# A change to a kernel

A Trainium2 kernel in raw Bass for eight cores. Each change is traced through the code before it is run; then its result is given, and at the end why.

## The inputs

From the reference program:

~~~python
kernel_name = 'mk_adaln_d1_jaxref_r8_9c6698'
~~~

The reference program's inputs, by name, type and shape, before any split over the cores:

~~~text
L0_attn_x: float32 [8, 1024, 128]
L0_attn_W_qk: float32 [128, 1024]
L0_attn_b_qk: float32 [1024]
L0_attn_W_v: float32 [128, 512]
L0_attn_b_v: float32 [512]
L0_attn_W_out: float32 [512, 128]
L0_attn_b_out: float32 [128]
L0_attn_ln_gamma: float32 [128]
L0_attn_ln_beta: float32 [128]
L0_ffn_W_lin: float32 [128, 128]
L0_ffn_b_lin: float32 [128]
L0_ffn_gate_w: float32 [8, 128]
L0_ffn_left: float32 [8, 128, 4]
L0_ffn_right: float32 [8, 4, 128]
L0_c: float32 [8, 128]
L0_wmod: float32 [128, 768]
~~~

## The kernel

This version passes the check below. Parts that the changes do not touch are left out, as marked.

~~~python
from contextlib import ExitStack
import concourse.bass as bass
from concourse import mybir
ALU = mybir.AluOpType
ACT = mybir.ActivationFunctionType
AX = mybir.AxisListType.X
F32 = mybir.dt.float32
F32R = mybir.dt.float32r
U32 = mybir.dt.uint32
I32 = mybir.dt.int32
P = 128
BANK = 512
# ... lines 13 to 19 left out
STAGES = 8
def wait(eng, sem, value):
    if value > 0:
        eng.wait_ge(sem, value)
class Steps:
    def __init__(self, eng, sem):
        self.eng, self.sem, self.n = eng, sem, 0
    def did(self, instruction):
        self.n += 1
        return instruction.then_inc(self.sem, 1)
    def settle(self, n=None):
        self.eng.wait_ge(self.sem, self.n if n is None else n)
def build_adaln(nc, x, w_qk, b_qk, w_v, b_v, w_out, vectors, w_fused, right, c_col, wmod, out):
    S, D = x.shape
    H, DH = 8, w_v.shape[1] // 8
    E, R, _ = right.shape
    PAIRS = H // 2
    HALVES = S // BANK
    JT = S // P
    IT = BANK // P
    ER = E * R
    MODS = wmod.shape[1] // D
    SCALE = DH ** -0.5
    FW = D + E + ER
    SA, CA, GA, SB, CB, GB = range(MODS)
    UNITS = [(0, 0), (0, 1)] + [(p, 0) for p in range(1, PAIRS)] + [(p, 1) for p in range(1, PAIRS)]
    NU = len(UNITS)
    LAST = NU - 1
    STEPS = NU * JT
    GROUPS = STEPS // 2
    FINISHED = [max(n for n, (_, half) in enumerate(UNITS) if half == q) for q in range(HALVES)]
    FIRST = [min(n for n, (_, half) in enumerate(UNITS) if half == q) for q in range(HALVES)]
# ... lines 52 to 55 left out
    LATER = [(1, 0), (1, 1), (1, 2), (2, 0), (2, 1), (2, 2), (3, 0), (3, 1), (3, 2), (1, 3), (2, 3), (3, 3)]
    EARLY = 2
    BETWEEN = {3: 4, 5: 5, 7: 6, 9: 7, 13: 9, 17: 10, 21: 11}
    BEHIND = {0: 2, 1: 3, 11: 8}
    assert D == P and 2 * DH == P and JT == 2 * IT and ER * IT == P and HALVES == 2
    with ExitStack() as ctx:
        def sb(name, shape, dt=F32):
            return ctx.enter_context(nc.sbuf_tensor(name, shape, dt))
        def sem(name):
            return ctx.enter_context(nc.semaphore(name))
# ... lines 66 to 73 stand in the diff
        late_den = ps_misc[:, 0:2 * IT]
# ... lines 75 to 87 stand in the diff
            n, i = divmod(r, JT)
            return n, ROW_ORDER[i]
        def h2_bank(q, i):
            return ps_misc[:, i * 2 * P:(i + 1) * 2 * P] if q == 0 else f_banks[1][i][:, 0:2 * P]
        def y_tile(q, k):
            return psum[:, 1 + q, k * P:(k + 1) * P]
        def tiles_at(q):
            return slice(q * IT, (q + 1) * IT)
        x_sb = sb("x_sb", [P, JT, D])
        xn = sb("xn", [P, JT, D])
        h_hi, h_lo = sb("h_hi", [P, S], F32R), sb("h_lo", [P, S], F32R)
        W = H * P + H * DH
        w_stage = sb("w_stage", [P, W])
        w_hi, w_lo = sb("w_hi", [P, W], F32R), sb("w_lo", [P, W], F32R)
        bqk_sb, bias_k, bias_q = sb("bqk_sb", [P, H]), sb("bias_k", [P, PAIRS]), sb("bias_q", [P, PAIRS])
        k_hi, k_lo = sb("k_hi", [P, PAIRS, S], F32R), sb("k_lo", [P, PAIRS, S], F32R)
        q_hi, q_lo = sb("q_hi", [P, PAIRS, S], F32R), sb("q_lo", [P, PAIRS, S], F32R)
# ... lines 105 to 109 left out
        firsts = [probs[4 + k // 2][:, k % 2 * BANK:(k % 2 + 1) * BANK] for k in range(4 + EARLY)]
# ... lines 111 to 119 left out
        wo_sb = sb("wo_sb", [P, PAIRS, D])
        ident = sb("ident", [P, P])
        ones = sb("ones", [P, DH])
        cT, sig = sb("cT", [P, 1]), sb("sig", [P, 1])
        wmod_sb = sb("wmod_sb", [P, MODS * D])
        modT = sb("modT", [P, MODS])
        gate_t = sb("gate_t", [P, 2])
        vecs = sb("vecs", [P, 4])
        y_bias = sb("y_bias", [P, 1])
        bv_sb = sb("bv_sb", [P, PAIRS])
# ... lines 130 to 148 left out
        norm_x = [Norm(f"norm_x{q}", IT) for q in range(HALVES)]
        norm_y = [Norm(f"norm_y{q}", IT) for q in range(HALVES)]
        norm_2 = [Norm(f"norm_2{q}", IT) for q in range(HALVES)]
        class FeedForward:
            def __init__(self, q):
                def take(n, *shape, dt=F32):
                    return sb(f"{n}_{q}", [P, *shape], dt)[:]
# ... lines 156 to 158 left out
                else:
                    self.yn, self.x2, self.x2b = (as_tiles(w_stage[:, i * BANK:(i + 1) * BANK]) for i in range(3))
                    self.h2T = xn[:, 0:IT, :].rearrange("p t d -> p (t d)")
# ... lines 162 to 170 left out
        def tokens_at(q):
            return slice(q * BANK, (q + 1) * BANK)
        x_landed = [sem(f"x_landed{i}") for i in range(2)]
        c_landed, wmod_landed, wmod2_landed, wqk_landed, wv_landed, bias_landed, wo_landed, wf_landed, right_landed, vecs_landed, wrest_landed = (
            sem(n) for n in ("c_landed", "wmod_landed", "wmod2_landed", "wqk_landed", "wv_landed", "bias_landed", "wo_landed", "wf_landed", "right_landed",
                             "vecs_landed", "wrest_landed"))
# ... lines 177 to 184 stand in the diff
        first_hi_made = [sem(f"first_hi_made{k}") for k in range(4)]
        full_made, first_lo_made, qk_mm, hi_made, lo_made = (sem(n) for n in ("full_made", "first_lo_made", "qk_mm", "hi_made", "lo_made"))
        first_m_made = [sem(f"first_m_made{i}") for i in range(2)]
        m_landed = [sem(f"m_landed{i}") for i in range(2)]
        rows_mm, rows_max, mx_made, max_turned, mT_made = (sem(n) for n in (
            "rows_mm", "rows_max", "mx_made", "max_turned", "mT_made"))
        cols_mm, exp_done, weighed, summed, late_summed = (sem(n) for n in (
            "cols_mm", "exp_done", "weighed", "summed", "late_summed"))
        den_mm, den_copied, rden_made, o_copied, o_made, out_mm, y_added, dve_own = (sem(n) for n in (
            "den_mm", "den_copied", "rden_made", "o_copied", "o_made", "out_mm", "y_added", "dve_own"))
        y_rest_made, shift_mm, y_turned, x2_made, x2b_made, xn2_made, h2_turned, h2_made, fused_mm, fused_read = (sem(n) for n in (
            "y_rest_made", "shift_mm", "y_turned", "x2_made", "x2b_made", "xn2_made", "h2_turned", "h2_made", "fused_mm", "fused_read"))
        logits_made, router_exp_made, tw_made, tw_turned, twT_made, lora_mm, part_made, early_made, out_made, stored = (sem(n) for n in (
# ... lines 198 to 200 left out
        W_PARTS = [slice(0, 2 * P), slice(H * P, W), slice(2 * P, H * P)]
        FIRST_MODS = slice(0, GA * D)
        LAST_MODS = slice(GA * D, MODS * D)
        def half_at(q, i):
            return slice((2 * q + i) * 2 * P, (2 * q + i + 1) * 2 * P)
        def head_rows(head):
            return slice(head * DH, (head + 1) * DH)
# ... lines 208 to 216 left out
        def stage_pairs(engine, at, landed):
            to, of = (w[:, at].rearrange("p (g n) -> p g n", n=2 * P) for w in (w_stage, w_qk))
            for here, there, n in ((0, DH, P), (P, 0, DH), (P + DH, 3 * DH, DH)):
                engine.dma_start(to[:, :, here:here + n], of[:, :, there:there + n]).then_inc(landed, 16)
        def qk_at(p, k):
            return k + 1 if p == 0 else 5 + LATER.index((p, k))
        def later(p, k):
            return LATER.index((p, k)) + 1
# ... lines 225 to 227 left out
            n, t = divmod(j, JT)
            return (late_summed, t - POOL_LAST) if n == LAST and t > POOL_LAST else (summed, n * (JT - 1) + max(t, 1))
        block = ctx.enter_context(nc.Block())
        @block.sync
        def _(sp):
            sp.dma_start(x_sb[:, tiles_at(0), :], x_tiles[:, tiles_at(0), :]).then_inc(x_landed[0], 16)
# ... lines 234 to 245 stand in the diff
                sp.dma_start(right_bd[k * ER:(k + 1) * ER, k, :], right.rearrange("e r o -> (e r) o")).then_inc(right_landed, 16)
            def maxima(n):
                wait(sp, mT_made, n)
                wait(sp, cols_mm, (n - 1) * JT)
                wait(sp, rows_zeroed, 2)
                for head in range(2):
                    sp.dma_start(m_rows[n % 2][head * DH:head * DH + 1, :].rearrange("o (t n) -> o t n", n=P).bitcast(F32),
                                 mT[n % 2][head * IT:(head + 1) * IT, :].bitcast(F32)).then_inc(m_landed[n % 2], 16)
            def store(q):
                for i in range(2):
                    wait(sp, *((early_made, 1) if q == 0 else (out_made, 2 + i * 2)))
                    at = slice(q * IT + i * 2, q * IT + i * 2 + 2)
                    sp.dma_start(out_tiles[:, at, :], ff[q].x2b[:, i * 2:i * 2 + 2, :]).then_inc(stored, 16)
# ... lines 259 to 262 left out
            sp.wait_ge(stored, 16 * 2 * HALVES)
        @block.gpsimd
        def _(pool):
            G = nc.gpsimd
            own = Steps(pool, pool_own)
            own.did(G.memset(ident[:], 0.0))
            own.settle()
            G.affine_select(out=ident[:], in_=ident[:], compare_op=ALU.not_equal, fill=1.0, base=0,
# ... lines 271 to 279 left out
            def weights_low(i):
                at = W_PARTS[i]
                wait(pool, w_hi_made, i + 1)
                G.tensor_tensor(w_lo[:, at], w_stage[:, at], w_hi[:, at].bitcast(F32), ALU.subtract).then_inc(w_lo_made, 1)
            def first_low(i):
                p, k = (0, i) if i < 4 else LATER[i - 4]
                wait(pool, full_made, i + 1)
# ... lines 287 to 298 stand in the diff
                first_low(i)
            G.iota(iota_u[:], pattern=[[0, IT], [1, E]], base=0, channel_multiplier=0)
            def normalize(n):
                wait(pool, o_copied, n + 1)
                wait(pool, rden_made, (n + 1) * IT)
                wait(pool, out_mm, n)
                G.tensor_tensor(oT[:], o_sb[:], rden[:], ALU.mult).then_inc(o_made, 1)
            def residual(i):
                q, part = divmod(i, 3)
# ... lines 308 to 315 stand in the diff
                    own.did(G.tensor_tensor(res[:, at, :], res[:, at, :], x_sb[:, at, :], ALU.add))
                else:
                    own.settle()
                    G.tensor_tensor(res[:, at, :], res[:, at, :], over_tiles(bc[:, 2, :]), ALU.add).then_inc(res_made, 1)
            def add_bias(q):
                wait(pool, x2_made, (q + 1) * IT)
                wait(pool, bc_used, 2)
                G.tensor_tensor(ff[q].x2b, ff[q].x2, over_tiles(bc[:, 4, :]), ALU.add).then_inc(x2b_made, 1)
            def sum_step(n, t):
# ... lines 325 to 331 left out
                G.tensor_tensor(total, so_far, probs[(n * JT + t) % RING][:], ALU.add).then_inc(summed, 1)
# ... lines 333 to 343 left out
            G.tensor_tensor(ff[0].x2b, ff[0].x2b, ff[0].yn, ALU.add).then_inc(early_made, 1)
        @block.scalar
        def _(act):
            A = nc.scalar
            act.dma_start(cT[:], c_col).then_inc(c_landed, 16)
            stage_pairs(act, W_PARTS[0], wqk_landed)
            act.dma_start(bqk_sb[:], b_qk).then_inc(bias_landed, 16)
            act.wait_ge(ident_made, 1)
# ... lines 352 to 360 stand in the diff
                wait(act, mod_made, 1)
                for i in range(2):
                    wait(act, x_turned, 2 * q + i + 1)
                    A.activation(h_hi[:, half_at(q, i)], x_bank(q, i), ACT.Identity, scale=modT[:, CA:CA + 1], bias=modT[:, SA:SA + 1]).then_inc(h_hi_made, 1)
            def first_high(k):
                wait(act, qk_mm, qk_at(0, k))
                A.activation(high(0, k), qk_bank(0, k), ACT.Identity, bias=bias(0, k)).then_inc(first_hi_made[k], 1)
            def full(i):
                p, k = (0, i) if i < 4 else LATER[i - 4]
                wait(act, qk_mm, qk_at(p, k))
                if i == 1:
                    wait(act, first_hi_made[1], 1)
                A.activation(firsts[i], qk_bank(p, k), ACT.Identity, bias=bias(p, k)).then_inc(full_made, 1)
            def make_high(i):
                p, k = LATER[i]
                wait(act, qk_mm, qk_at(p, k))
                A.activation(high(p, k), qk_bank(p, k), ACT.Identity, bias=bias(p, k)).then_inc(hi_made, 1)
            def v_copy(j):
                wait(act, v_mm, j + 1)
                A.copy(v[:, j, :], v_bank(j)).then_inc(v_made, 1)
            def factors_copy(i):
                wait(act, bc_turned, i + 1)
                some = slice(0, IT) if i == 0 else slice(IT, N_COLS)
                A.copy(bc[:, some, :], as_tiles(ps_misc[:, 0:(some.stop - some.start) * D])).then_inc(bc_made, 1)
            def o_copy(n):
                wait(act, weighed, (n + 1) * JT)
                wait(act, o_made, n)
                A.copy(o_sb[:], ps_o).then_inc(o_copied, 1)
            def den_copy(n):
                wait(act, den_mm, n + 1)
                wait(act, rden_made, n * IT)
                A.copy(den_sb[:], ps_misc).then_inc(den_copied, 1)
            def h2_copy(q, i):
                wait(act, h2_turned, 2 if q == 0 else i + 3)
                A.copy(ff[q].h2T[:, i * 2 * P:(i + 1) * 2 * P], h2_bank(q, i)).then_inc(h2_made, 1)
            def router_exp(q):
                wait(act, logits_made, q + 1)
                A.activation(ff[q].ex, ff[q].lg, ACT.Exp).then_inc(router_exp_made, 1)
            def weighted_copy(q):
                wait(act, tw_turned, q + 1)
                A.copy(ff[q].twT, tw_bank).then_inc(twT_made, 1)
            def exp_step(j):
                if j >= RING:
                    wait(act, weighed, j - RING + 1)
                    wait(act, *sums_before(j - RING))
                elif j >= 4:
# ... lines 407 to 440 stand in the diff
            for g in range(GROUPS):
# ... lines 442 to 447 stand in the diff
                if n >= 1 and part == 0:
                    o_copy(n - 1)
                    den_copy(n - 1)
                if g in BETWEEN:
                    make_high(BETWEEN[g])
                if (n, part) in ((2, 3), (3, 3)):
                    factors_copy(n - 2)
                if g in BEHIND:
                    make_high(BEHIND[g])
# ... lines 457 to 459 left out
            def output_part():
                wait(act, lora_mm, 2)
                wait(act, fused_read, IT)
                for t in range(IT):
                    A.activation(ff[0].yn[:, t, :], as_tiles(lora_bank(0, t // 2))[:, t % 2, :], ACT.Identity,
# ... lines 465 to 467 left out
            A.copy(ff[1].yn, as_tiles(psum[:, 2, :])).then_inc(y_rest_made, 1)
# ... lines 469 to 476 left out
        def _(dve):
            V = nc.vector
            own = Steps(dve, dve_own)
            def moments(norm, tiles, first=0, n=IT):
                for k in range(n):
                    own.did(V.bn_stats(norm.st[:, first + k, :], tiles[:, k, :]))
            def inverse_std_psum(norm, stage):
                ve, rs, rt, first, second = (small[:, i * IT:(i + 1) * IT] for i in range(5))
# ... lines 485 to 498 left out
                elif stage == 5:
                    for factor, (a, _) in zip((first, second), RSQRT_FACTORS):
                        own.did(V.scalar_tensor_tensor(out=factor, in0=rt, scalar=a, in1=norm.rt[:], op0=ALU.add, op1=ALU.mult))
                else:
                    factor, (_, b) = ((first, second)[stage - 6], RSQRT_FACTORS[stage - 6])
                    own.did(V.scalar_tensor_tensor(out=norm.rs[:], in0=factor, scalar=b, in1=norm.rs[:], op0=ALU.add, op1=ALU.mult))
                norm.last = own.n
            def inverse_std(norm, stage):
                own.settle(norm.last if stage else None)
                if stage == 0:
                    for k in range(norm.tiles):
                        own.did(V.bn_aggr(norm.mv[:, k, :], norm.st[:, k, :]))
                elif stage == 1:
                    own.did(V.tensor_scalar(norm.ve[:], norm.mv[:, :, 1], LN_EPS, None, ALU.add))
                elif stage == 2:
                    own.did(V.tensor_scalar(norm.rs[:].bitcast(I32), norm.ve[:].bitcast(I32), -0.5, RSQRT_BITS, ALU.mult, ALU.add))
                elif stage == 3:
                    own.did(V.tensor_tensor(norm.rt[:], norm.rs[:], norm.rs[:], ALU.mult))
                elif stage == 4:
                    own.did(V.scalar_tensor_tensor(out=norm.rt[:], in0=norm.rt[:], scalar=RSQRT_UNIT, in1=norm.ve[:], op0=ALU.mult, op1=ALU.mult))
                elif stage == 5:
                    for factor, (a, _) in zip((norm.ve, norm.rt), RSQRT_FACTORS):
                        own.did(V.scalar_tensor_tensor(out=factor[:], in0=norm.rt[:], scalar=a, in1=norm.rt[:], op0=ALU.add, op1=ALU.mult))
                else:
                    factor, (_, b) = ((norm.ve, norm.rt)[stage - 6], RSQRT_FACTORS[stage - 6])
# ... lines 524 to 541 stand in the diff
                    dve.wait_ge(silu_exp, 1)
                    own.did(V.tensor_scalar(sig[:], sig[:], 1.0, None, ALU.add))
                if stage == 4:
                    own.did(V.reciprocal(sig[:], sig[:]))
# ... lines 546 to 559 stand in the diff
                    wait(dve, h_hi_made, 2 * q + i + 1)
                    V.tensor_scalar(h_raw[:, half_at(q, i)], x_bank(q, i), modT[:, CA:CA + 1], modT[:, SA:SA + 1], ALU.mult, ALU.add).then_inc(h_made, 1)
            def first_high(k):
                wait(dve, qk_mm, qk_at(0, k))
                V.tensor_scalar(high(0, k), qk_bank(0, k), bias(0, k), None, ALU.add).then_inc(first_hi_made[k], 1)
            def gates(stage):
                mods, gate, col = ([tile[:, m:m + 1] for m in range(n)] for tile, n in ((modT, MODS), (gate_t, 2), (cols, N_COLS)))
                own.settle()
                if stage == 0:
                    own.did(V.tensor_scalar(mods[CB], mods[CB], 1.0, None, ALU.add))
                    for i, m in enumerate((GA, GB)):
                        own.did(V.tensor_scalar(gate[i], mods[m], -1.0, None, ALU.mult))
                if stage == 1:
                    for i, m in enumerate((GA, GB)):
                        own.did(V.tensor_tensor(gate[i], gate[i], mods[m], ALU.max))
                        own.did(V.tensor_scalar(mods[m], mods[m], 0.0, 2.0, ALU.is_ge, ALU.mult))
                if stage == 2:
                    for i, m in enumerate((GA, GB)):
                        own.did(V.tensor_scalar(gate[i], gate[i], GATE_FLOOR, None, ALU.max))
                        own.did(V.tensor_scalar(mods[m], mods[m], -1.0, None, ALU.add))
                if stage == 3:
                    for i, m in enumerate((GA, GB)):
# ... lines 582 to 588 left out
                if stage == 5:
                    V.tensor_scalar(col[2], col[2], RSQRT2, None, ALU.mult).then_inc(cols_made, 1)
            def gated_weights():
                dve.wait_ge(bc_made, 2)
# ... lines 593 to 597 left out
                V.tensor_tensor(rightb[:], right_bd[:], over_tiles(bc[:, 3, :]), ALU.mult).then_inc(bc_used, 1)
            def scaled_weights():
# ... lines 600 to 603 left out
                V.tensor_scalar(wfb[:], wfb[:], modT[:, CB:CB + 1], None, ALU.mult).then_inc(bc_used, 1)
            def make_low(i):
                p, k = LATER[i]
                wait(dve, hi_made, i + 1)
                V.scalar_tensor_tensor(out=low(p, k), in0=qk_bank(p, k), scalar=bias(p, k), in1=high(p, k).bitcast(F32),
                                       op0=ALU.add, op1=ALU.subtract).then_inc(lo_made, 1)
# ... lines 610 to 619 left out
            def max_rows(n):
                wait(dve, max_turned, n + 1)
                wait(dve, m_landed[n % 2], m_at(n - 2))
                V.tensor_copy(mT[n % 2][:], ps_misc[0:2 * IT, 0:P]).then_inc(mT_made, 1)
# ... lines 624 to 629 left out
            def normalize(n):
# ... lines 631 to 633 left out
                V.tensor_tensor(oT[:], o_sb[:], rden[:], ALU.mult).then_inc(o_made, 1)
            def add_y(n):
# ... lines 636 to 639 left out
                if n == FIRST[half]:
                    V.tensor_scalar(y, ps_misc, y_bias[:], None, ALU.add).then_inc(y_added, 1)
                else:
                    V.tensor_tensor(y, ps_misc, y, ALU.add).then_inc(y_added, 1)
            def late_sum(t, at):
# ... lines 645 to 647 left out
                V.tensor_tensor(total[:, at], total[:, at], probs[j % RING][:, at], ALU.add).then_inc(late_summed, 1)
# ... lines 649 to 663 left out
            def y_norm(q):
                c, norm = ff[q], norm_y[q]
# ... lines 666 to 672 left out
                wait(dve, res_made, q + 1)
                for i in range(IT + 1):
                    if i < IT:
                        V.scalar_tensor_tensor(out=x2_at(q, i), in0=y_at(q, i), scalar=norm.rs[:, i:i + 1],
                                               in1=res[:, q * IT + i, :], op0=ALU.mult, op1=ALU.add).then_inc(x2_made, 1)
# ... lines 678 to 680 left out
            def x2_norm(q):
                c, norm = ff[q], norm_2[q]
                for stage in range(STAGES):
                    (inverse_std_psum if q == 0 else inverse_std)(norm, stage)
                    if 1 <= stage <= IT:
                        k = stage - 1
                        V.tensor_scalar(c.yn[:, k, :], x2_at(q, k), norm.mv[:, k, 0:1], None, ALU.subtract).then_inc(xn2_made, 1)
# ... lines 688 to 695 left out
            def read_linear(q, t):
# ... lines 697 to 699 left out
                V.scalar_tensor_tensor(out=c.x2b[:, t, :], in0=f_tile(f_banks[q][i], k)[:, 0:D], scalar=norm_2[q].rs[:, t:t + 1],
                                       in1=c.x2b[:, t, :], op0=ALU.mult, op1=ALU.add).then_inc(fused_read, 1)
# ... lines 702 to 708 left out
            def route(q):
# ... lines 710 to 719 left out
                own.did(V.tensor_tensor(c.sel0, c.sel0, c.ex, ALU.mult))
                chosen = own.n
                own.did(V.tensor_reduce(c.rsm, c.ex, AX, ALU.add))
                own.settle(chosen)
                V.tensor_tensor(c.tw.rearrange("p (t e r) -> p t e r", t=IT, r=R), c.lt[:, :, E:E + ER].rearrange("p t (e r) -> p t e r", r=R),
                                c.sel0.unsqueeze(3).broadcast_to([P, IT, E, R]), ALU.mult).then_inc(tw_made, 1)
# ... lines 726 to 730 left out
            def output(i):
                q, c = 1, ff[1]
                own.settle()
                wait(dve, lora_mm, i + 3)
                wait(dve, fused_read, (q + 1) * IT)
                for k in range(2):
                    t = i * 2 + k
                    V.scalar_tensor_tensor(out=c.x2b[:, t, :], in0=as_tiles(lora_bank(q, i))[:, k, :], scalar=c.rrs[:, t:t + 1],
                                           in1=c.x2b[:, t, :], op0=ALU.mult, op1=ALU.add).then_inc(out_made, 1)
# ... lines 740 to 761 stand in the diff
            V.tensor_copy(m_rows[0][DH:DH + 1, :], first_max[DH:DH + 1, :]).then_inc(first_m_made[1], 1)
            for r in range(JT + 1, LEAD):
                row_max(r)
            for g in range(GROUPS):
                n, part = divmod(g, IT)
                if 2 * g + LEAD < STEPS:
# ... lines 768 to 827 left out
                read_router(1, k)
            logits(1)
            route(1)
            read_rest(1)
            for i in range(2):
                output(i)
# ... lines 834 to 845 stand in the diff
                T.matmul(bank, weights(w_lo, p, k), h_hi[:, toks], start=False, stop=False)
            def qk_end(p, k):
                if p == 0:
                    wait(pe, h_lo_made[k // 2], 1)
                T.matmul(qk_bank(p, k), weights(w_hi, p, k), h_lo[:, tokens_at(k // 2)], start=False, stop=True).then_inc(qk_mm, 1)
            def qk_product(i):
                wait(pe, w_lo_made, 3)
                qk_begin(*LATER[i])
                qk_end(*LATER[i])
            def v_product(j):
                bank, at, toks = v_bank(j), W_PARTS[1], slice(j * P, (j + 1) * P)
                T.matmul(bank, h_hi[:, toks], w_hi[:, at], start=True, stop=False)
                T.matmul(bank, h_hi[:, toks], w_lo[:, at], start=False, stop=False)
                T.matmul(bank, h_lo[:, toks], w_hi[:, at], start=False, stop=True).then_inc(v_mm, 1)
            def high_there(p, k):
                wait(pe, *((first_hi_made[k], 1) if p == 0 else (hi_made, later(p, k))))
            def low_there(p, k):
                if p == 0 or later(p, k) <= EARLY:
                    wait(pe, first_lo_made, k + 1 if p == 0 else 4 + later(p, k))
                else:
                    wait(pe, lo_made, later(p, k) - EARLY)
            def rows(r):
                n, i = row_at(r)
                pair, half = UNITS[n]
                q0, keys = half * BANK + i // 2 * P, tokens_at(i % 2)
                if i == 0:
                    high_there(pair, 0)
                    high_there(pair, 2 * half + 1)
                if i == 1:
                    high_there(pair, 2)
                wait(pe, rows_max, r - 1 if r < LEAD else r)
                for head in range(2):
                    at = head_rows(head)
                    mm = T.matmul(rows_banks(r)[:, head, :], q_hi[at, pair, q0:q0 + P], k_hi[at, pair, keys], start=True, stop=True)
                mm.then_inc(rows_mm, 1)
            def turn_max(n):
                wait(pe, mx_made, n + 1)
                T.transpose(ps_misc[0:2 * IT, 0:P], mx[:], ident[:]).then_inc(max_turned, 1)
            def turn_first_max():
                wait(pe, mx_made, 1)
                for i in range(2 * IT):
                    row = i // IT * DH
                    mm = T.matmul(first_max[row:row + 1, i % IT * P:(i % IT + 1) * P], mx[:, i:i + 1], ident[:], start=True, stop=True)
                mm.then_inc(max_turned, 1)
            def columns(j):
# ... lines 891 to 903 left out
                if j == 0:
                    for made in first_m_made:
                        wait(pe, made, 1)
# ... lines 907 to 909 left out
                for head in range(2):
                    at = head_rows(head)
                    mm = T.matmul(banks[:, head, :], minus[at, :], m_rows[n % 2][at, :], start=False, stop=True)
                mm.then_inc(cols_mm, 1)
            def weigh(j):
# ... lines 915 to 918 left out
                for head in range(2):
                    h = 2 * UNITS[n][0] + head
                    mm = T.matmul(ps_o[head * DH:(head + 1) * DH, :], v[:, t, h * DH:(h + 1) * DH],
                                  probs[j % RING][:, head * BANK:(head + 1) * BANK], start=(t == 0), stop=(t == JT - 1))
                mm.then_inc(weighed, 1)
            def denominators(n):
                wait(pe, *sums_before(n * JT + JT - 1))
                for head in range(2):
                    mm = T.matmul(ps_misc[head * DH:(head + 1) * DH, :], ones[:], prob_sum[n % 2][:, head * BANK:(head + 1) * BANK],
                                  start=True, stop=True)
                mm.then_inc(den_mm, 1)
            def project(n):
                wait(pe, o_made, n + 1)
                T.matmul(ps_misc, wo_sb[:, UNITS[n][0], :], oT[:], start=True, stop=True).then_inc(out_mm, 1)
            def late_denominators():
                for head in range(2):
                    wait(pe, late_summed, JT - 1 - POOL_LAST + head)
                    for k in range(IT):
                        at, i = head * BANK + k * P, 2 * k + head
                        mm = T.matmul(late_den[:, i:i + 1], prob_sum[LAST % 2][:, at:at + P], ones[:, 0:1], start=True, stop=True)
                mm.then_inc(den_mm, 1)
            def late_project():
                wait(pe, o_copied, NU)
                for k in range(IT):
                    for head in range(2):
                        at = head_rows(head)
                        mm = T.matmul(y_late[head][:, k * P:(k + 1) * P], o_sb[at, k * P:(k + 1) * P], wo_sb[at, UNITS[LAST][0], :], start=True, stop=True)
                mm.then_inc(out_mm, 1)
            def shift_product():
                wait(pe, bc_used, 1)
                T.matmul(ps_misc[:, 0:FW], modT[:, SB:SB + 1].broadcast_to([P, P]), wfb[:], start=True, stop=True).then_inc(shift_mm, 1)
            def turn_factors(some):
                wait(pe, cols_made, 1)
                for k in some:
                    at = slice(k % IT * D, (k % IT + 1) * D)
                    mm = T.transpose(ps_misc[:, at], cols[:, k:k + 1].broadcast_to([P, P]), ident[:])
                mm.then_inc(bc_turned, 1)
            def y_turn(q, k):
                T.transpose(y_tile(q, k), y_acc[:, q * BANK + k * P:q * BANK + (k + 1) * P], ident[:]).then_inc(y_turned, 1)
            def h2_turn(q, i):
                for k in range(2):
                    wait(pe, xn2_made, q * IT + i * 2 + k + 1)
                    mm = T.transpose(h2_bank(q, i)[:, k * P:(k + 1) * P], ff[q].yn[:, i * 2 + k, :], ident[:])
                mm.then_inc(h2_turned, 1)
            def fused(q, i):
                wait(pe, bc_used, 2)
                wait(pe, h2_made, q * 2 + i + 1)
                for k in range(2):
                    at = slice((i * 2 + k) * P, (i * 2 + k + 1) * P)
                    mm = T.matmul(f_tile(f_banks[q][i], k)[:, 0:FW], ff[q].h2T[:, at], wfb[:], start=True, stop=True)
                mm.then_inc(fused_mm, 1)
            def weighted_turn(q):
                wait(pe, tw_made, q + 1)
                T.transpose(tw_bank, ff[q].tw, ident[:]).then_inc(tw_turned, 1)
            def experts(q):
                wait(pe, twT_made, q + 1)
                for i in range(2):
                    T.matmul(lora_bank(q, i), ff[q].twT, rightb[:, i * 2:i * 2 + 2, :].rearrange("p t d -> p (t d)"),
                             start=True, stop=True).then_inc(lora_mm, 1)
# ... lines 978 to 983 stand in the diff
            pe.wait_ge(silu_made, 1)
            def modulation(bank, first, n):
                for m in range(n):
# ... lines 987 to 1039 stand in the diff
            pe.wait_ge(v_made, 4)
            for g in range(GROUPS):
                n, part = divmod(g, IT)
                j = 2 * g
                if 0 < g and j + LEAD < STEPS:
# ... lines 1045 to 1050 stand in the diff
                    rows(LEAD)
                elif j + 1 + LEAD < STEPS:
                    rows(j + 1 + LEAD)
                if part == 1 and 1 <= n <= 5:
                    pe.wait_ge(den_copied, n)
                    qk_product(BETWEEN[g])
# ... lines 1057 to 1062 left out
                if part == 3 and n <= 1:
                    pe.wait_ge(mT_made, n + 1)
                    qk_product(BETWEEN[g])
# ... lines 1066 to 1080 left out
                if g == 0:
                    pe.wait_ge(full_made, 5)
                    v_product(4)
                    pe.wait_ge(full_made, 6)
                    v_product(5)
                    rows(LEAD + 1)
                    for i in range(6, JT):
                        pe.wait_ge(v_made, i - 1)
                        v_product(i)
                    pe.wait_ge(v_made, JT)
# ... lines 1091 to 1093 left out
                if part == 0 and n >= 1:
                    if n <= 3:
                        pe.wait_ge(lo_made, 2 * n + 1)
                    elif n == 4:
                        pe.wait_ge(bc_made, 2)
# ... lines 1099 to 1103 left out
                if g in BEHIND:
                    if g == 1:
                        pe.wait_ge(lo_made, 1)
                    if g > 1:
                        pe.wait_ge(bc_made, 1)
# ... lines 1109 to 1183 left out
~~~

## The check

Each version is built for the chip and then run in the instruction-level simulator with its race detector on. The run must end, and the outputs must be finite and agree with the reference within bounds. A version can fail by a data race, a semaphore race, a deadlock, NaN or inf, wrong values, a read of memory that it has not written, or a refusal by the build. The simulator fills memory that was never written with NaN and refuses most reads of bytes that still belong to an earlier tile.

## Change 1, to the kernel above

~~~diff
--- before.py
+++ after.py
@@ -66,8 +66,8 @@
         psum = ctx.enter_context(nc.psum_tensor("psum", [P, 8, BANK], F32))
         ps_rows, ps_rows2 = psum[:, 0:2, :], psum[:, 4:6, :]
         ps_o, ps_misc = psum[:, 6, :], psum[:, 7, :]
-        late_mods = psum[:, 2, :]
-        first_max = psum[:, 6, :]
+        late_mods, ybias_bank = psum[:, 5, :], psum[:, 7, :]
+        first_max = psum[:, 7, :]
         f_banks = [[psum[:, 0, :], psum[:, 1, :]], [psum[:, 3, :], psum[:, 4, :]]]
         small = psum[:, 0, 0:8 * IT]
         y_late = [psum[:, 3, :], psum[:, 4, :]]
@@ -75,13 +75,13 @@
         tw_bank = psum[:, 5, 0:P]
         warm_bank = psum[:, 5, :]
         def x_bank(q, i):
-            return psum[:, 2 * q + i, 0:2 * P]
+            return psum[:, 6 * q + i, 0:2 * P]
         def scores(j):
             return psum[:, 2 + j % 2 * 2:4 + j % 2 * 2, :]
         def v_bank(j):
-            return psum[:, (2 if j < IT else 6) + j % 2, :]
+            return psum[:, j if j in (2, 3) else 6 + j % 2, :]
         def qk_bank(p, k):
-            return psum[:, 4 + k, :] if p == 0 else psum[:, 6 + k, :] if (p, k) in LATER[:EARLY] else ps_misc
+            return psum[:, 2 + k % 2, :] if p == 0 else psum[:, 6 + k, :] if (p, k) in LATER[:EARLY] else ps_misc
         def rows_banks(r):
             return ps_rows2 if r < LEAD and r % 2 == 1 else ps_rows
         def row_at(r):
@@ -177,8 +177,8 @@
         ident_made, minus_made, rows_zeroed, right_zeroed, pool_own, bc_used = (
             sem(n) for n in ("ident_made", "minus_made", "rows_zeroed", "right_zeroed", "pool_own", "bc_used"))
         bias_made, w_hi_made, w_lo_made, v_mm, v_made = (sem(n) for n in ("bias_made", "w_hi_made", "w_lo_made", "v_mm", "v_made"))
-        silu_exp, silu_made, mod_mm, mod_made, cols_made, bc_turned, bc_made, res_made = (sem(n) for n in (
-            "silu_exp", "silu_made", "mod_mm", "mod_made", "cols_made", "bc_turned", "bc_made", "res_made"))
+        silu_exp, silu_made, mod_mm, mod_made, mods_made, cols_made, bc_turned, bc_made, res_made = (sem(n) for n in (
+            "silu_exp", "silu_made", "mod_mm", "mod_made", "mods_made", "cols_made", "bc_turned", "bc_made", "res_made"))
         xn1st_made, xn2nd_made, x_scaled, x_turned, h_made, h_hi_made, ybias_mm, ybias_made = (
             sem(n) for n in ("xn1st_made", "xn2nd_made", "x_scaled", "x_turned", "h_made", "h_hi_made", "ybias_mm", "ybias_made"))
         h_lo_made = [sem(f"h_lo_made{q}") for q in range(HALVES)]
@@ -234,12 +234,12 @@
             sp.dma_start(x_sb[:, tiles_at(1), :], x_tiles[:, tiles_at(1), :]).then_inc(x_landed[1], 16)
             sp.dma_start(wmod_sb[:, FIRST_MODS], wmod[:, FIRST_MODS]).then_inc(wmod_landed, 16)
             sp.wait_ge(x_landed[1], 16)
+            sp.dma_start(wmod_sb[:, LAST_MODS], wmod[:, LAST_MODS]).then_inc(wmod2_landed, 16)
             sp.dma_start(w_stage[:, W_PARTS[1]], w_v).then_inc(wv_landed, 16)
-            sp.dma_start(wmod_sb[:, LAST_MODS], wmod[:, LAST_MODS]).then_inc(wmod2_landed, 16)
-            stage_pairs(sp, W_PARTS[2], wrest_landed)
             sp.dma_start(wo_sb[:], w_out.rearrange("(g p) n -> p g n", p=P)).then_inc(wo_landed, 16)
             sp.dma_start(bv_sb[:], b_v).then_inc(wo_landed, 16)
             sp.dma_start(vecs[:], vectors).then_inc(vecs_landed, 16)
+            stage_pairs(sp, W_PARTS[2], wrest_landed)
             sp.dma_start(wf[:], w_fused).then_inc(wf_landed, 16)
             sp.wait_ge(right_zeroed, 1)
             for k in range(IT):
@@ -287,12 +287,12 @@
                 if i < 4:
                     wait(pool, first_hi_made[k], 1)
                 G.tensor_tensor(low(p, k), firsts[i], high(p, k).bitcast(F32), ALU.subtract).then_inc(first_lo_made, 1)
-            weights_low(0)
+            for i in range(2):
+                weights_low(i)
             first_low(0)
             wait(pool, h_made, 4)
             wait(pool, h_hi_made, 4)
             G.tensor_tensor(h_lo[:, tokens_at(1)], h_raw[:, tokens_at(1)], h_hi[:, tokens_at(1)].bitcast(F32), ALU.subtract).then_inc(h_lo_made[1], 1)
-            weights_low(1)
             first_low(1)
             weights_low(2)
             for i in range(2, 4 + EARLY):
@@ -308,8 +308,8 @@
                 at = tiles_at(q)
                 if part == 0:
                     wait(pool, bc_made, 2)
-                    wait(pool, xn1st_made, 2 * (q + 1))
-                    wait(pool, xn2nd_made, 2 * (q + 1))
+                    wait(pool, xn1st_made, 2)
+                    wait(pool, xn2nd_made, 2 + IT * q)
                     own.did(G.tensor_tensor(res[:, at, :], xn[:, at, :], over_tiles(bc[:, 1, :]), ALU.mult))
                 elif part == 1:
                     own.settle()
@@ -352,9 +352,10 @@
             A.activation(late_rden[:, 0:1], ident[:, 0:1], ACT.Exp)
             act.wait_ge(c_landed, 16)
             A.activation(sig[:], cT[:], ACT.Exp, scale=-1.0).then_inc(silu_exp, 1)
-            act.wait_ge(bias_landed, 16)
-            for to, of, first in ((bias_k, 1, 0), (bias_k, 0, 1), (bias_q, 0, 0), (bias_q, 1, 1)):
-                A.copy(to[head_rows(first), :], bqk_sb[head_rows(of), first::2]).then_inc(bias_made, 1)
+            def place_bias():
+                act.wait_ge(bias_landed, 16)
+                for to, of, first in ((bias_k, 1, 0), (bias_k, 0, 1), (bias_q, 0, 0), (bias_q, 1, 1)):
+                    A.copy(to[head_rows(first), :], bqk_sb[head_rows(of), first::2]).then_inc(bias_made, 1)
             def split_w(i):
                 A.copy(w_hi[:, W_PARTS[i]], w_stage[:, W_PARTS[i]]).then_inc(w_hi_made, 1)
             def h_high(q):
@@ -407,34 +408,33 @@
                     wait(act, first_lo_made, min(2 * (j - 3), 4 + EARLY))
                 wait(act, cols_mm, j + 1)
                 A.activation(probs[j % RING][:], scores(j).rearrange("p k n -> p (k n)"), ACT.Exp, scale=SCALE).then_inc(exp_done, 1)
-            act.wait_ge(wqk_landed, 48)
-            split_w(0)
             def scaled_rows(q):
                 wait(act, x_scaled, q + 1)
-                for k in range(2, IT):
+                for k in range(2 if q == 0 else 0, IT):
                     t = q * IT + k
                     A.activation(xn[:, t, :], x_sb[:, t, :], ACT.Identity, scale=norm_x[q].rs[:, k:k + 1], bias=norm_x[q].rt[:, k:k + 1]).then_inc(xn2nd_made, 1)
             scaled_rows(0)
+            act.wait_ge(wqk_landed, 48)
+            split_w(0)
             h_high(0)
-            wait(act, bias_made, 4)
+            place_bias()
+            act.wait_ge(wv_landed, 16)
+            split_w(1)
             first_high(0)
-            scaled_rows(1)
             full(0)
             full(1)
+            scaled_rows(1)
             h_high(1)
-            act.wait_ge(wv_landed, 16)
-            split_w(1)
+            act.wait_ge(wrest_landed, 48)
             first_high(2)
             first_high(3)
-            act.wait_ge(wrest_landed, 48)
             split_w(2)
-            for i in range(2, 4):
-                full(i)
-            for i in range(EARLY):
-                for j in range(2 * i, 2 * i + 2):
-                    v_copy(j)
-                make_high(i)
-                full(4 + i)
+            full(2)
+            full(3)
+            for j in range(IT):
+                v_copy(j)
+            make_high(0)
+            full(4)
             act.wait_ge(max_turned, 1)
             act.wait_ge(rows_zeroed, 2)
             A.copy(m_rows[0][0:1, :], first_max[0:1, :]).then_inc(first_m_made[0], 1)
@@ -442,6 +442,9 @@
                 n, part = divmod(g, IT)
                 for j in range(2 * g, 2 * g + 2):
                     exp_step(j)
+                    if j == 0:
+                        make_high(1)
+                        full(5)
                 if g == 0:
                     for j in range(IT, JT):
                         v_copy(j)
@@ -524,18 +527,14 @@
                     own.did(V.scalar_tensor_tensor(out=norm.rs[:], in0=factor[:], scalar=b, in1=norm.rs[:], op0=ALU.add, op1=ALU.mult))
                 norm.last = own.n
             own.did(V.memset(ones[:], 1.0))
-            def x_moments(q):
-                dve.wait_ge(x_landed[q], 16)
-                moments(norm_x[q], x_sb[:, tiles_at(q), :])
+            def x_moments(q, first, n):
+                moments(norm_x[q], x_sb[:, q * IT + first:q * IT + first + n, :], first, n)
             def x_scale(q):
                 norm = norm_x[q]
                 own.settle()
                 V.scalar_tensor_tensor(out=norm.rt[:], in0=norm.mv[:, :, 0], scalar=-1.0, in1=norm.rs[:], op0=ALU.mult, op1=ALU.mult).then_inc(x_scaled, 1)
-                wait(dve, x_scaled, q + 1)
-                for k in range(2):
-                    t = q * IT + k
-                    V.tensor_scalar(xn[:, t, :], x_sb[:, t, :], norm.rs[:, k:k + 1], norm.rt[:, k:k + 1], ALU.mult, ALU.add).then_inc(xn1st_made, 1)
-            x_moments(0)
+            dve.wait_ge(x_landed[0], 16)
+            x_moments(0, 0, IT)
             for stage in range(STAGES):
                 inverse_std(norm_x[0], stage)
                 if stage == 2:
@@ -546,14 +545,15 @@
                 if stage == 6:
                     V.tensor_tensor(sig[:], sig[:], cT[:], ALU.mult).then_inc(silu_made, 1)
             x_scale(0)
-            x_moments(1)
-            inverse_std(norm_x[1], 0)
+            wait(dve, x_scaled, 1)
+            for k in range(2):
+                V.tensor_scalar(xn[:, k, :], x_sb[:, k, :], norm_x[0].rs[:, k:k + 1], norm_x[0].rt[:, k:k + 1], ALU.mult, ALU.add).then_inc(xn1st_made, 1)
             dve.wait_ge(mod_mm, 1)
             own.did(V.tensor_copy(modT[:, SA:GA], ps_misc[:, 0:GA]))
-            inverse_std(norm_x[1], 1)
             own.settle()
             V.tensor_scalar(modT[:, CA:CA + 1], modT[:, CA:CA + 1], 1.0, None, ALU.add).then_inc(mod_made, 1)
-            inverse_std(norm_x[1], 2)
+            dve.wait_ge(x_landed[1], 16)
+            x_moments(1, 0, 2)
             def make_h(q):
                 wait(dve, mod_made, 1)
                 for i in range(2):
@@ -740,22 +740,23 @@
             make_h(0)
             wait(dve, h_made, 2)
             V.tensor_tensor(h_lo[:, tokens_at(0)], h_raw[:, tokens_at(0)], h_hi[:, tokens_at(0)].bitcast(F32), ALU.subtract).then_inc(h_lo_made[0], 1)
-            for stage in range(3, 5):
-                inverse_std(norm_x[1], stage)
+            x_moments(1, 2, 2)
+            inverse_std(norm_x[1], 0)
             wait(dve, bias_made, 4)
             first_high(1)
-            for stage in range(5, STAGES):
+            for stage in range(1, STAGES):
                 inverse_std(norm_x[1], stage)
             x_scale(1)
+            dve.wait_ge(mod_mm, 2)
+            V.tensor_copy(modT[:, GA:MODS], late_mods[:, 0:MODS - GA]).then_inc(mods_made, 1)
             for r in range(JT):
                 row_max(r)
                 if r == 0:
-                    make_h(1)
-                if r == 2:
                     dve.wait_ge(ybias_mm, 1)
                     dve.wait_ge(vecs_landed, 16)
-                    own.did(V.tensor_copy(modT[:, GA:MODS], late_mods[:, 0:MODS - GA]))
-                    V.tensor_tensor(y_bias[:], late_mods[:, MODS:MODS + 1], vecs[:, 0:1], ALU.add).then_inc(ybias_made, 1)
+                    V.tensor_tensor(y_bias[:], ybias_bank[:, 0:1], vecs[:, 0:1], ALU.add).then_inc(ybias_made, 1)
+                if r == 1:
+                    make_h(1)
             row_max(JT)
             dve.wait_ge(max_turned, 1)
             dve.wait_ge(rows_zeroed, 2)
@@ -834,12 +835,14 @@
         @block.tensor
         def _(pe):
             T = nc.tensor
-            def x_turn(q):
-                for i, made in enumerate((xn1st_made, xn2nd_made)):
-                    for k in range(2):
-                        wait(pe, made, 2 * q + k + 1)
-                        mm = T.transpose(x_bank(q, i)[:, k * P:(k + 1) * P], xn[:, q * IT + i * 2 + k, :], ident[:])
-                    mm.then_inc(x_turned, 1)
+            def x_turn(q, i):
+                for k in range(2):
+                    if q == 0:
+                        wait(pe, (xn1st_made, xn2nd_made)[i], k + 1)
+                    else:
+                        wait(pe, xn2nd_made, 2 + i * 2 + k + 1)
+                    mm = T.transpose(x_bank(q, i)[:, k * P:(k + 1) * P], xn[:, q * IT + i * 2 + k, :], ident[:])
+                mm.then_inc(x_turned, 1)
             def qk_begin(p, k):
                 bank, toks = qk_bank(p, k), tokens_at(k // 2)
                 T.matmul(bank, weights(w_hi, p, k), h_hi[:, toks], start=True, stop=False)
@@ -978,6 +981,9 @@
             def keep_warm(bank, n):
                 for _ in range(n):
                     T.matmul(bank, ident[:], over_tiles(ident[:]), start=True, stop=True)
+            def fill(bank, n):
+                for _ in range(n):
+                    T.matmul(psum[:, bank, 0:P], ident[:], ident[:], start=True, stop=True)
             pe.wait_ge(ident_made, 1)
             keep_warm(f_banks[0][0], 5)
             pe.wait_ge(wmod_landed, 16)
@@ -987,53 +993,59 @@
                     mm = T.matmul(bank[:, m:m + 1], wmod_sb[:, (first + m) * D:(first + m + 1) * D], sig[:], start=True, stop=True)
                 mm.then_inc(mod_mm, 1)
             modulation(ps_misc, SA, 2)
-            x_turn(0)
+            for i in range(2):
+                x_turn(0, i)
+            fill(5, 3)
             pe.wait_ge(w_lo_made, 1)
             wait(pe, h_hi_made, 2)
             for k in range(2):
                 qk_begin(0, k)
+            fill(5, 1)
             for k in range(2):
                 qk_end(0, k)
+            fill(5, 4)
             wait(pe, h_made, 2)
             rows(0)
-            x_turn(1)
+            pe.wait_ge(wmod2_landed, 16)
+            modulation(late_mods, GA, MODS - 2)
+            pe.wait_ge(mod_made, 1)
+            pe.wait_ge(wo_landed, 32)
+            for p in range(PAIRS):
+                mm = T.matmul(ybias_bank[:, 0:1], wo_sb[:, p, :], bv_sb[:, p:p + 1], start=(p == 0), stop=(p == PAIRS - 1))
+            mm.then_inc(ybias_mm, 1)
+            pe.wait_ge(mods_made, 1)
+            rows(1)
+            x_turn(1, 0)
+            rows(2)
+            pe.wait_ge(ybias_made, 1)
+            fill(7, 1)
+            x_turn(1, 1)
+            rows(3)
             pe.wait_ge(full_made, 2)
-            rows(1)
+            fill(3, 2)
             wait(pe, h_hi_made, 4)
-            pe.wait_ge(mod_made, 1)
             for k in range(2, 4):
                 qk_begin(0, k)
-            wait(pe, h_made, 4)
-            pe.wait_ge(wmod2_landed, 16)
-            modulation(late_mods, GA, MODS - 2)
-            rows(2)
             for k in range(2, 4):
                 qk_end(0, k)
-            pe.wait_ge(wo_landed, 32)
-            for p in range(PAIRS):
-                mm = T.matmul(late_mods[:, MODS:MODS + 1], wo_sb[:, p, :], bv_sb[:, p:p + 1], start=(p == 0), stop=(p == PAIRS - 1))
-            mm.then_inc(ybias_mm, 1)
-            rows(3)
             pe.wait_ge(w_lo_made, 2)
-            pe.wait_ge(ybias_made, 1)
+            wait(pe, h_made, 4)
             v_product(0)
             rows(4)
+            rows(5)
             v_product(1)
+            rows(6)
             pe.wait_ge(full_made, 3)
             pe.wait_ge(first_hi_made[2], 1)
-            qk_product(0)
-            rows(5)
-            pe.wait_ge(v_made, 1)
             v_product(2)
-            rows(6)
-            pe.wait_ge(v_made, 2)
-            v_product(3)
             rows(7)
             pe.wait_ge(full_made, 4)
             pe.wait_ge(first_hi_made[3], 1)
-            qk_product(1)
+            v_product(3)
             rows(8)
-            pe.wait_ge(full_made, 5)
+            pe.wait_ge(v_made, 1)
+            qk_product(0)
+            pe.wait_ge(v_made, 2)
             turn_first_max()
             for r in range(9, LEAD):
                 rows(r)
@@ -1045,6 +1057,7 @@
                     rows(j + LEAD)
                 columns(j)
                 if g == 0:
+                    qk_product(1)
                     pe.wait_ge(rows_max, LEAD - 1)
                 columns(j + 1)
                 if g == 0:
~~~

### Trace

1. The diff, in order.
 - Banks: `late_mods` 2→5, new `ybias_bank` 7, `first_max` 6→7, `x_bank(q,i)` = 0,1,6,7, `v_bank(0..7)` = 6,7,2,3,6,7,6,7, `qk_bank(0,k)` = 2,3,2,3.
 - Semaphore `mods_made` added.
 - Sync: the `LAST_MODS` load moves ahead of the `w_v` load, and the `wo_sb`/`bv_sb`/`vecs` loads move ahead of `stage_pairs(sp, W_PARTS[2], ...)`.
 - Pool: `weights_low(1)` moves before `first_low(0)`; `residual` waits `xn1st_made` 2 and `xn2nd_made` 2+4q.
 - Scalar: bias copies become `place_bias()`, called after `h_high(0)`; `wait(act, bias_made, 4)` is deleted; `scaled_rows(1)` covers four tiles; `split_w`, `full`, `v_copy` and `make_high` are reordered.
 - Vector: `x_moments` split, only tiles 0 and 1 normalized here, modT's late columns copied under `mods_made`, `make_h(1)` after `row_max(1)`.
 - Tensor: `x_turn(q,i)`, `fill`, and a new opening order.

2. Early PSUM use. `keep_warm` writes bank 0, then `x_turn(0,0)` and `x_turn(0,1)` write banks 0 and 1. The readers are scalar `h_high(0)` and vector `make_h(0)`, the latter behind `wait(dve, h_hi_made, 2 * q + i + 1)`. `rows(0)` rewrites banks 0,1 after h_hi_made 2 and h_made 2. Both readers are finished.

3. Bank 5. `fill(5, ...)` has no reader, then `modulation(late_mods, ...)` raises mod_mm to 2. Vector waits `mod_mm, 2`, copies and increments `mods_made`. PE waits `mods_made, 1` before `rows(1)`, which writes banks 4,5. Closed.

4. Bank 7. The first `modulation` result in ps_misc is read by vector; it then settles and increments mod_made. PE waits `mod_made, 1` before writing `ybias_bank`. The y_bias read increments ybias_made, waited before `fill(7, 1)` and `x_turn(1, 1)`. Closed. Bias inputs are covered by `wo_landed, 32` (two DMAs, full count) and `vecs_landed, 16`.

5. Does a later vector `gates` call read modT[GA:] without a wait, since the copy no longer counts in `own`? PE waits `mods_made` before `rows(1)`, and rows_mm rises after that. The body of `row_max` is left out, but it must wait for its product, so row_max(1) puts the copy before anything later on the vector engine. No `gates` call appears before that row loop in the printed lines.

6. Counts. xn1st_made reaches 2. xn2nd_made reaches 2 from q=0 and 6 after q=1. `x_turn(1,0)` waits 3,4 and `x_turn(1,1)` waits 5,6. `residual(q=1)` waits 2+4 = 6. All match.

7. qk banks. qk(0,0) and qk(0,1) fill banks 2,3. Readers: scalar `first_high(0)`, `full(0)`, `full(1)` and vector `first_high(1)`. `full(1)` waits `first_hi_made[1]`, and `rows(0)` has waited both high semaphores. `pe.wait_ge(full_made, 2)` precedes `fill(3, 2)` and `qk_begin(0, 2)`. Closed. v_product(2) in bank 2 follows full_made 3 and first_hi_made[2]; v_product(3) in bank 3 follows full_made 4 and first_hi_made[3].

8. Banks 6,7 after `x_turn(1, ...)`. v_product(0) and (1) come after h_hi_made 4 and h_made 4. qk_product(0) in bank 6 waits v_made 1. `turn_first_max` in bank 7 waits v_made 2. qk_product(1) in bank 7 follows columns(0), which waits both first_m_made, so both readers of first_max are done. The scores of columns(0) use banks 2,3 after `v_made, 4`.

9. Deadlock search. Scalar: exp_step(0) needs columns(0), then make_high(1) needs qk_mm 6, which PE issues straight after columns(0). PE's wait for full_made 6 comes later; full(5) follows make_high(1). Vector waits mod_mm 2 only after first_high(1), while PE needs first_hi_made[1] for `rows(0)`: in order. `rows(3)` needs rows_max 2, which comes before `make_h(1)`. make_h(1) needs h_hi_made 4; that comes from `scaled_rows(1)`, `x_turn(1, ...)` and `h_high(1)`, none of which waits for it. Apart from the scalar work ahead of them, split_w(1) and split_w(2) wait only on DMA. No cycle.

10. `firsts` live in probs[4..6]. exp_step(4), (5), (6) wait first_lo_made 2, 4, 6, so the late full(5) into probs[6] is still guarded.

11. The bias tiles. `place_bias` runs `A.copy(to[head_rows(first), :], ...).then_inc(bias_made, 1)` four times on the scalar engine. Next come `act.wait_ge(wv_landed, 16)`, `split_w(1)`, `first_high(0)`. The last is `A.activation(high(0, k), qk_bank(0, k), ACT.Identity, bias=bias(0, k))`, with bias_k's column for pair 0 as its operand. The old order had `wait(act, bias_made, 4)` in front. Does another wait imply it?
 - wv_landed is incremented by a sync DMA that does not depend on the scalar engine.
 - `wait(act, qk_mm, 1)`: PE before that needs w_lo_made 1, h_hi_made 2 and h_lo_made[0]. w_lo_made 1 follows w_hi_made 1, from split_w(0), ahead of place_bias. h_hi_made 2 is from h_high(0), also ahead. h_lo_made[0] comes from vector after `make_h(0)`, and vector's `wait(dve, bias_made, 4)` stands after that subtraction.
 So no chain runs from the bias copies to first_high(0).

12. Does scalar queue order alone suffice? The Trainium skill page on VectorE says that a same-engine read after write is not made safe by the pipeline, and cites a ScalarE accumulator output read stale as the next op's `scale`; it also reports that one intervening DVE op hid the effect. Here split_w(1) lies between, so silicon might return good data. That does not give an ordering: AWS's compiler treats such an edge as needing a semaphore. The same code waits on its own increments elsewhere (`wait(dve, h_made, 2)`, `wait(dve, x_scaled, 1)`), even with interleaved work in `settle(norm.last)`.

13. `full(0)` reads the same bias with only qk_mm 1, so it is equally open. `full(1)` waits first_hi_made[1], which vector raises after bias_made 4, so everything from full(1) on is ordered.

14. Weighing. Bank moves, counts and waits for the new PE order all close; the riskiest of them, bank 7's five uses, closes through mod_made, ybias_made, h_made and v_made. The remaining fault is the bias read in `first_high(0)` (then `full(0)`) against the `place_bias` copies, with no semaphore path. It is present on every schedule. The expected outcome is a reported data race on bias_k; the residual doubt is whether the detector counts scalar queue order with an instruction in between as enough.

Verdict before the run: it fails with a data race (chance of passing: 27 in 100).

### Result

The version failed with a data race.

~~~text
RaceCondition: Single-core race (core 0)
READ(bias_k) without proper synchronization with prior op WRITE(bias_k) which is Activation instruction #13, but this READ is only synchronized with Activation instructions through #12.
Prior Instruction I-380 : ACT TensorCopy wait:S[bias_landed]>=16 out=[dt.float32@bias_k_set:[[4, 64], [1, 4]]] in=[dt.float32@bqk_sb_set+512:[[8, 64], [2, 4]]]  update:S[bias_made]++1
Current Instruction I-387 : ACT Activation wait:S[qk_mm]>=1 out=[dt.float32r@k_hi_set:[[4096, 128], [1, 512]]] in=[dt.float32@psum_set+1024:[[4096, 128], [1, 512]], dt.float32@bias_k_set:[[4, 128], [1, 1]], 1, 0] func=ActivationFunctionType.Identity  update:S[first_hi_made0]++1
~~~

## Trying a fix

Steps 11 to 13 found this. I-380 is a `place_bias` copy into `bias_k`, Activation instruction #13. I-387 is `first_high(0)`, covered only through #12 by `S[qk_mm]>=1`. The scalar engine must see `bias_made` at 4 before `first_high(0)`, which also covers `full(0)`.

~~~diff
--- before.py
+++ after.py
@@ -421,4 +421,5 @@
             act.wait_ge(wv_landed, 16)
             split_w(1)
+            wait(act, bias_made, 4)
             first_high(0)
             full(0)
~~~

Only the four copies raise `bias_made`, so count 4 means that all have completed, and every later scalar read of the bias tiles stands behind it. The copies need only `bias_landed` and earlier scalar work, so the wait can close no cycle. It sits after `split_w(1)`, which keeps the new order. The remaining risk is a second race hidden by this early stop, such as the late `modT` columns; the printed waits order those through `mods_made`. Chance of passing: 88 in 100.

The patched version passed the check.

The pass confirms that waiting for `bias_made` 4 on the scalar engine cures the fault; the patched version was not run on a chip. It restores the deleted wait after `split_w(1)`, so the reordering stays. It gives up only the freedom of `first_high(0)` to start before the copies complete. The end of `place_bias()` would serve too, but would hold `split_w(1)` as well. Step 5's argument that `mods_made` orders later `modT` reads rests partly on `row_max`'s left-out body.

## Why change 1 failed

The rule comes from the message: for a compute instruction on the scalar engine that reads what an earlier one wrote, being later on the same engine's queue is not synchronization; completion needs a wait or an explicit drain. Before the change, `wait(act, bias_made, 4)` protected the bias reads.

Chip harm is unclear and not run. The Trainium skill's VectorE page measures stale same-engine reads, a ScalarE case included, and lists one intervening DVE op as removing the effect. Here the intervening work, `split_w(1)`, is on ScalarE.

The trace in hindsight. The forecast was right, for the right cause. Step 11 decided it by walking `qk_mm` 1 back to its prerequisites and finding none behind the bias copies. The result settles the doubt that step 14 left: the detector does not accept queue order, even with `split_w(1)` in between. Step 13's second reader, `full(0)`, is not named by the message; the patched version orders it with the same wait.

Step 14 is false on "bank 7's five uses". Through `qk_product(1)` there are seven: first `modulation`, `ybias_bank`, `fill(7, 1)`, `x_turn(1, 1)`, `v_product(1)`, `first_max`, `qk_product(1)`. The verdict does not depend on it. Step 5 leaned on the left-out body of `row_max`. The patched version's pass agrees in the simulator with the conclusions of steps 2 to 10.

To carry over. To be carried over as a rule: when a change moves producer instructions on an engine or drops that engine's wait on its own semaphore, trace every later same-engine reader's remaining waits back, and check that one of them, or an explicit drain, implies the producers' completion.
